# A change to a kernel

A Trainium2 kernel in raw Bass. Each change is traced through the code before it is run; then its result is given, and at the end why.

## The inputs

From the reference program:

~~~python
kernel_name = 'mk_gnn_resnorm_d4_gnn_r8_40c523'
~~~

The reference program's inputs, by name, type and shape:

~~~text
x: float32 [6250, 96]
src: int32 [106250]
dst: int32 [106250]
edge_attr_96: float32 [106250, 96]
edge_weight: float32 [106250]
L0_gnn_Wq: float32 [96, 96]
L0_gnn_bq: float32 [96]
L0_gnn_Wk: float32 [96, 96]
L0_gnn_bk: float32 [96]
L0_gnn_We: float32 [96, 96]
L0_gnn_be: float32 [96]
L0_gnn_Wv: float32 [96, 96]
L0_gnn_bv: float32 [96]
L1_gnn_W_self1: float32 [96, 96]
L1_gnn_W_neigh1: float32 [96, 96]
L1_gnn_W_pool: float32 [96, 96]
L1_gnn_b_pool: float32 [96]
L1_gnn_W_self2: float32 [96, 96]
L1_gnn_W_neigh2: float32 [96, 96]
L1_gnn_g1: float32 [96]
L1_gnn_beta1: float32 [96]
L1_gnn_g2: float32 [96]
L1_gnn_beta2: float32 [96]
L2_gnn_weight: float32 [96, 96]
L2_gnn_bias: float32 [96]
L3_gnn_W: float32 [96, 96]
L3_gnn_bias: float32 [96]
L3_gnn_gamma: float32 [96]
L3_gnn_beta: float32 [96]
~~~

## The kernel

This version passes the check below. Parts that the changes do not touch are left out, as marked.

~~~python
from contextlib import ExitStack
import concourse.bass as bass
from concourse import mybir
P = 128
TQ = 4
QE = TQ * P
GQ = 4
GP = GQ // 2
CT = 4
CN = CT * P
HEADS = 8
RJ = 8
PARTS = 3
LN_EPS = 1e-5
BN_EPS = 1e-5
BN_DIM = 6
ALU = mybir.AluOpType
ACT = mybir.ActivationFunctionType
F32 = mybir.dt.float32
BF16 = mybir.dt.bfloat16
I32 = mybir.dt.int32
AX_X = mybir.AxisListType.X
def node_tiles(n):
    return -(-n // P)
def q_tiles(n):
    return -(-(n + P) // P)
def edge_tiles(e):
    return -(-e // (P * TQ * GQ)) * TQ * GQ
def wait(eng, sem, value):
    if isinstance(value, int) and value <= 0:
        return
    if isinstance(sem, Signal):
        eng.wait_ge(sem.sem, value + sem.base)
    else:
        eng.wait_ge(sem, value)
def counts(done):
    return done.sem if isinstance(done, Signal) else done
class Signal:
    def __init__(self, sem, base):
        self.sem, self.base = sem, base
class Steps:
    def __init__(self, eng, sem, pin):
        self.eng, self.sem, self.n, self.pin = eng, sem, 0, pin
    def did(self, ins):
        ins.then_inc(self.sem, 1)
        self.n += 1
    def settle(self):
        self.eng.wait_ge(self.sem, self.n)
def gnn_kernel(nc, N, E, dims, a):
    F = dims["F"]
    NT, QT, ET = node_tiles(N), q_tiles(N), edge_tiles(E)
    NP, NPQ, EP = NT * P, QT * P, ET * P
    NQ, NG = ET // TQ, ET // TQ // GQ
    NC = -(-NT // CT)
    QC = -(-QT // CT)
    RP = ET // RJ
    D = F // HEADS
    F1 = F + 1
    KV, PAIR = 2 * F, 2 * F
    SC = F + HEADS
    AGG = SC + 1
    ACC = NP + QE
    assert RP <= P and F % 32 == 0 and AGG <= P
    def tiles_of(c, n=NT):
        return range(c * CT, min(n, (c + 1) * CT))
    def upper(c):
        return sum(len(tiles_of(m)) > 2 for m in range(c + 1))
    def valid(c):
        return min(N, (c + 1) * CN) - c * CN
    def ready(c):
        left = N - min(N, (c + 1) * CN)
        return -(-(E - left) // QE) - 1
    TAIL = ready(0) // GQ
    assert TAIL > 14
    def ripe(slot, lag):
        return [c for c in range(NC) if ready(c) + lag == slot]
    ctx = ExitStack()
    with ctx:
        def sb(name, shape, dt=F32):
            return ctx.enter_context(nc.sbuf_tensor(name, shape, dt))
        def sem(name):
            return ctx.enter_context(nc.semaphore(name))
        def sems(name, n):
            return [sem(f"{name}{m}") for m in range(n)]
        def dram(name, shape, dt=F32):
            return nc.dram_tensor(name, shape, dt, kind="Internal").ap()
# ... lines 87 to 93 left out
        deg_row = dram("deg_row", (NT, P))
        ident = sb("ident", [P, P])
        iota_s = sb("iota_s", [P, P])
        iota_col = sb("iota_col", [P, 1])
        ones = sb("ones", [P, P])
# ... lines 99 to 152 left out
        def carve(words):
            nonlocal at
            at += words
            return first_only[:, at - words:at]
# ... lines 157 to 173 left out
        W = RJ * P
        prep = [spare[:, at + m * W:at + (m + 1) * W] for m in range(3)]
        assert at + 3 * W + ET + 2 * NQ <= 2 * NP
        QB = 4
# ... lines 178 to 193 left out
        bank = [ctx.enter_context(nc.psum_tensor(f"bank{n}", [P, 512], F32)) for n in range(8)]
# ... lines 195 to 198 left out
        def quad(b, w):
            return b[:, 0:TQ * w].rearrange("p (j f) -> p j f", j=TQ)
        def over(v, n):
            return v.rearrange("p (t o) -> p t o", o=1).to_broadcast([P, v.shape[-1], n])
        iota_over = iota.rearrange("p (o e) -> p o e", o=1).to_broadcast([P, TQ, P])
        iota_over_hi = bank[7][:, 0:NT].rearrange("p (o e) -> p o e", o=1).to_broadcast([P, TQ, NT])
        made, made_col = sem("made"), sem("made_col")
        ready_v, ready_p = sem("ready_v"), sem("ready_p")
# ... lines 207 to 229 left out
            def __init__(self, n):
                self.n = n
                self.same_done, self.agg_done, self.held, self.copied = (Signal(x, n * NQ) for x in edge_sems)
                self.rows = n * NG * 16 * TQ
# ... lines 234 to 252 left out
        QUERIES = 6
        PREP = 16
        assert QC - QUERIES <= PREP - 8 and NC <= PREP - 2 and PREP % GQ == 0
        def query(q):
            return q + QUERIES if isinstance(q, int) and q + QUERIES < QC else None
        block = ctx.enter_context(nc.Block())
        def rolled(eng, body, parts):
            for lo, hi, _, kind in parts:
                for i in range(lo, hi):
                    body(i, kind)
        PLAIN = [(0, 1, False, True), (1, TAIL, True, True), (TAIL, NG, False, True)]
        FIRST = [(0, PREP // GQ, False, True), (PREP // GQ, TAIL, True, True), (TAIL, NG, False, True)]
        SIDE = NT // GQ
        WITH_SIDE = [(0, 1, False, True), (1, SIDE, True, True), (SIDE, SIDE + 1, False, True),
                     (SIDE + 1, TAIL, True, False), (TAIL, NG, False, False)]
        def side_tile(q, kind):
            return kind and (not isinstance(q, int) or q < NT)
        def static(q):
            return isinstance(q, int)
        NODES = "targets are sorted node numbers, and every node has an edge"
        LATE = NQ - TAIL * GQ - 1
        COUNT = -(-LATE // GQ)
        COUNTED = [(0, COUNT, False, True), (COUNT, TAIL, True, True), (TAIL, NG, False, True)]
        def count_of(q, k):
            if not static(q):
                return [(q, q + LATE, (k + LATE) % 2)]
            if q < LATE:
                return [(q, 2 * q, 0), (NQ - LATE + q, 2 * q + 1, 1)]
            return [(q, q + LATE, (q + LATE) % 2)] if q < NQ - LATE else []
        def chunk(t, c):
            return t[0:F, c * CN:c * CN + len(tiles_of(c)) * P]
        def rows_of(t, c, lo, hi):
            n = len(tiles_of(c))
            return t.rearrange("(t p) w -> p t w", p=P)[:, c * CT:c * CT + n, lo:hi]
        def pair_row(t, g):
            return t.rearrange("(g h) e -> g (h e)", h=2)[bass.ds(g, 1), :]
        def by_row(t):
            return t.rearrange("(p j) e -> p (j e)", j=RJ)
        def load_attr(sp, g, h):
            sp.dma_start(attr[0:F, 2 * h:2 * h + 2, :], a["attr_cols"][:, bass.ds(g * (2 * QE), 2 * QE)]).then_inc(attr_in[h], 16)
        def load_rank(sp, g, h):
            sp.dma_start(rank_row[:, 2 * h:2 * h + 2, :], pair_row(rank_rows, g).to_broadcast([P, 2 * QE])).then_inc(rank_in[h], 16)
        def load_keep(sp, g, h):
            sp.dma_start(keep_row[:, 2 * h:2 * h + 2, :], pair_row(keep_rows, g).to_broadcast([F, 2 * QE])).then_inc(keep_in[h], 16)
        def store_query(sp, c):
            n = len(tiles_of(c, QT))
            wait(sp, q_split, c + 1)
            sp.dma_start(q_table.rearrange("(t p) w -> p t w", p=P)[:, c * CT:c * CT + n, :],
                         q_all[:, c % QB, 0:n, :]).then_inc(q_outs[c % QB], 16)
        def load_windows(sp, q, k):
            if static(q):
                c = min(q, QC - 1)
                wait(sp, q_outs[c % QB], (c // QB + 1) * 16)
            _, first = nc.values_load_multi_w_load_instructions(starts[0:1, bass.ds(q * TQ, TQ)], engines=[sp.engine],
                                                                min_val=0, max_val=NPQ - P, skip_runtime_bounds_check_because=NODES)
            for j in range(TQ):
                sp.dma_start(q_win[:, k, j, :], q_table[bass.ds(first[j], P), :]).then_inc(win_in[k], 16)
        def store_pair(sp, c):
            n = len(tiles_of(c))
            wait(sp, a_x, c + 1)
            sp.dma_start(rows_of(pair_table, c, 0, F), x_nodes[:, c * CT:c * CT + n, :]).then_inc(x_outs[c % 2], 16)
            wait(sp, a_relu, c + 1)
            sp.dma_start(rows_of(pair_table, c, F, PAIR), half[:, c % 2, 0:n, :]).then_inc(relu_outs[c % 2], 16)
        def store_h(sp, c):
            wait(sp, d_table, c + 1)
            sp.dma_start(rows_of(h_table, c, 0, F), half[:, c % 2, 0:len(tiles_of(c)), :]).then_inc(d_outs[c % 2], 16)
        def store_out(sp, c):
            wait(sp, e_table, c + 1)
            n = len(tiles_of(c))
            sp.dma_start(a["out"][:, c * CT:c * CT + n, :], half[:, c % 2, 0:n, :]).then_inc(e_outs[c % 2], 16)
        @block.sync
        def _(sp):
            edges = (0, CN, 4 * CN, 7 * CN, 10 * CN, NPQ)
            def load_x(m):
                sp.dma_start(x_cols[0:F, edges[m]:edges[m + 1]], a["x_cols"][:, edges[m]:edges[m + 1]]).then_inc(x_in[m], 16)
# ... lines 328 to 330 left out
            def load_between(c):
# ... lines 332 to 338 left out
                if c == 3:
                    sp.dma_start(first_b, a["tile_first"].to_broadcast([P, ET])).then_inc(s_cols, 16)
                if c == 4:
                    sp.dma_start(rank_col[:].bitcast(I32), a["dst_cols"]).then_inc(s_cols, 16)
                if c == 5:
                    sp.dma_start(quad_i[:, 0, :], a["quad_first"].to_broadcast([P, NQ])).then_inc(s_quads, 16)
                    sp.dma_start(quad_i[:, 1, :], a["quad_before"].to_broadcast([P, NQ])).then_inc(s_quads, 16)
                if c == 6:
                    wait(sp, ranked, 1)
                    sp.dma_start(by_row(rank_rows), rank_b).then_inc(rows_out, 16)
                    sp.dma_start(beta[:], a["L3_gnn_beta"].rearrange("(o f) -> o f", o=1).to_broadcast([P, F])).then_inc(s_beta, 16)
                if c == 8:
                    wait(sp, ready_v, 5)
# ... lines 352 to 362 left out
            for h in range(GP):
                load_rank(sp, h, h)
            for q in range(GQ):
                store_query(sp, q)
                load_windows(sp, q, q)
            for c in range(GQ, QUERIES):
                store_query(sp, c)
            sp.dma_start(weights[:, 4 * F:11 * F], a["weights"][:, 4 * F:11 * F]).then_inc(s_rows, 16)
            sp.dma_start(bn_par[:], a["columns"]).then_inc(s_rows, 16)
            sp.dma_start(ib_t[:, F:F1], a["L3_gnn_bias"].rearrange("(f o) -> f o", o=1)).then_inc(s_rows, 16)
            sp.dma_start(gamma[:], a["L3_gnn_gamma"].rearrange("(o f) -> o f", o=1).to_broadcast([F1, F])).then_inc(s_rows, 16)
            sp.dma_start(rhs_u[F:F1, 0:F], a["L2_gnn_bias"].rearrange("(o f) -> o f", o=1)).then_inc(s_rows, 16)
            def first_pass(i, kind):
                for h in range(GP):
                    g = i * GP + h
                    if not (static(i) and i == NG - 1):
                        for k in (2 * h, 2 * h + 1):
                            c = query(i * GQ + k if static(i) else i)
                            if c is not None:
                                store_query(sp, c)
                        wait(sp, q_done, g * 2 + 2)
                        load_attr(sp, g + GP, h)
                        load_rank(sp, g + GP, h)
                        for k in (2 * h, 2 * h + 1):
                            load_windows(sp, i * GQ + GQ + k, k)
                        if static(i) and 0 < g < PREP // 2:
                            for c in (2 * g - 2, 2 * g - 1):
                                if c < NC:
                                    here = slice(c * CT, c * CT + len(tiles_of(c)))
                                    sp.dma_start(x_nodes[:, here, :], a["x_nodes"][:, here, :]).then_inc(s_nodes, 16)
                        if static(i) and g == 1:
                            sp.dma_start(rank_last[:].bitcast(I32), a["dst_next"]).then_inc(s_next, 16)
                        if static(i) and g == PREP // 2 - 4:
                            for b in range(QB):
                                wait(sp, q_outs[b], 16 * len(range(b, QC, QB)))
                            sp.dma_start(edge_2, by_row(a["dst_tiles"])).then_inc(s_again, 16)
                            sp.dma_start(prev_i, by_row(a["dst_before"])).then_inc(s_again, 16)
                        if static(i) and g == PREP // 2 - 1:
                            wait(sp, ranked, 2)
                            sp.dma_start(by_row(keep_rows), keep_b).then_inc(keep_out, 16)
                    if static(i):
                        for slot in (2 * g, 2 * g + 1):
                            for c in ripe(slot, 2):
                                store_pair(sp, c)
            rolled(sp, first_pass, FIRST)
            for slot in (NQ, NQ + 1):
                for c in ripe(slot, 2):
                    store_pair(sp, c)
            wait(sp, deg_copied, 1)
            sp.dma_start(deg_row, deg_t[:]).then_inc(deg_out, 16)
            sp.wait_ge(keep_out, 16)
            load_keep(sp, 0, 0)
            load_keep(sp, 1, 1)
            wait(sp, deg_out, 16)
            sp.dma_start(r_wide, deg_row.rearrange("(o t) p -> o (t p)", o=1).to_broadcast([F, NP])).then_inc(deg_in_wide, 16)
            def second_pass(i, kind):
                for h in range(GP):
                    g = i * GP + h
                    if not (static(i) and i == NG - 1):
                        wait(sp, scan_done, g * 2 + 2)
                        load_keep(sp, g + GP, h)
            rolled(sp, second_pass, COUNTED)
            for c in range(NC):
                wait(sp, c_table, c + 1)
                sp.dma_start(rows_of(ci_table, c, 0, F), half[:, c % 2, 0:len(tiles_of(c)), :]).then_inc(c_outs[c % 2], 16)
            sp.dma_start(weight_col[:], a["weight_cols"]).then_inc(s_weight, 16)
            for slot in range(NQ + 2):
                for c in ripe(slot, 2):
                    store_h(sp, c)
            for slot in range(NQ + 3):
                for c in ripe(slot, 3):
                    store_out(sp, c)
            for b in range(2):
                wait(sp, e_outs[b], 16 * len(range(b, NC, 2)))
        def edge_pass_pool(pool, table, width, freed):
            for q in range(NQ):
                k = q % GQ
                wait(pool, freed, q - GQ + 1)
                for j in range(TQ):
                    t = q * TQ + j
                    pool.indirect_dma_start(rows[:, k, j, 0:width], None, table,
                                            bass.IndirectOffsetOnAxis(ap=src_idx[:, t:t + 1], axis=0)).then_inc(rows_in[k], 16)
        @block.gpsimd
        def _(pool):
            pool.memset(ident[:], 0.0).then_inc(made, 1)
            pool.wait_ge(made, 1)
            pool.affine_select(out=ident[:], in_=ident[:], compare_op=ALU.not_equal, fill=1.0, base=0,
                               pattern=[[-1, P]], channel_multiplier=1).then_inc(made, 1)
            pool.iota(iota_s[:], [[1, P]], base=0, channel_multiplier=0, allow_small_or_imprecise_dtypes=True).then_inc(made_col, 1)
            pool.iota(iota_col[:], [[0, 1]], base=0, channel_multiplier=1, allow_small_or_imprecise_dtypes=True).then_inc(made_col, 1)
            pool.wait_ge(made_col, 2)
            for n, (tile, value) in enumerate(((x_cols[F:F1, 4 * CN:NPQ], 1.0), (msg[:, :, :, SC:AGG], 1.0), (acc[:, 3 * CT * KV:ACC], 0.0), (x_turn[F:F1, :], 1.0))):
                wait(pool, ready_p, n)
                pool.memset(tile, value).then_inc(ready_p, 1)
            pool.wait_ge(ready_p, 4)
            pool.wait_ge(s_src, 16)
            for b in range(3):
                wait(pool, kv_outs[b], 16 * len(range(b, NC, 3)))
            edge_pass_pool(pool, kv_table, KV, msg_done)
            for b in range(2):
                wait(pool, x_outs[b], 16 * len(range(b, NC, 2)))
                wait(pool, relu_outs[b], 16 * len(range(b, NC, 2)))
            edge_pass_pool(pool, pair_table, PAIR, passes[1].agg_done)
            for c in range(NC):
                wait(pool, c_both, c + 1)
                pool.tensor_scalar(chunk(acc_max, c), chunk(acc, c), 0.0, -0.99, ALU.min, ALU.mult).then_inc(c_slope, 1)
                wait(pool, c_slope, c + 1)
                pool.tensor_tensor(chunk(acc, c), chunk(acc, c), chunk(acc_max, c), ALU.add).then_inc(c_leak, 1)
            for b in range(2):
                wait(pool, c_outs[b], 16 * len(range(b, NC, 2)))
            edge_pass_pool(pool, ci_table, F, passes[2].agg_done)
            for b in range(2):
                wait(pool, d_outs[b], 16 * len(range(b, NC, 2)))
            edge_pass_pool(pool, h_table, F, passes[3].agg_done)
        @block.tensor
        def _(pe):
            pe.wait_ge(s_kv, 16)
            for c in range(NC):
                for m, lo in enumerate((0, 1, 4, 7, 10)):
                    if c == lo:
                        pe.wait_ge(x_in[m], 16)
                pe.wait_ge(ready_v, 2 if c == 0 else 3)
                if c == 4:
                    pe.wait_ge(ready_p, 1)
                wait(pe, kv_act, c - 1)
                wait(pe, kv_dve, upper(c - 2))
                for m, t in enumerate(tiles_of(c)):
                    mm = pe.matmul(bank[2 * (c % 2) + m // 2][:, (m % 2) * KV:(m % 2 + 1) * KV], x_cols[:, t * P:(t + 1) * P],
                                   w_kv, start=True, stop=True)
                mm.then_inc(kv_mm, 1)
            pe.wait_ge(s_weights, 16)
            def queries(c):
                wait(pe, q_scaled, c - 1)
                for m, t in enumerate(tiles_of(c, QT)):
                    mm = pe.matmul(bank[5 + c % 2][:, m * F:(m + 1) * F], x_cols[:, t * P:(t + 1) * P], w_q, start=True, stop=True)
                mm.then_inc(q_mm, 1)
            for c in range(QUERIES):
                queries(c)
            pe.wait_ge(kv_act, NC)
            pe.wait_ge(kv_dve, upper(NC - 1))
            def turn_weights():
                pe.wait_ge(made, 2)
                pe.wait_ge(prep_done, 1)
                pe.wait_ge(s_rows, 16 * 5)
                pe.wait_ge(s_beta, 16)
                pe.wait_ge(q_scaled, QC)
                pe.transpose(bank[6][0:F, 0:F1], w_2, ident[0:F1, 0:F1])
                pe.matmul(bank[5][0:F, 0:F], center[:], w_3, start=True, stop=True).then_inc(turned_w, 1)
            def fold_weights():
                pe.wait_ge(copied_w, 1)
                pe.matmul(bank[6][0:F1, 0:F], w2_t[:], w3_c[:], start=True, stop=True)
                pe.matmul(bank[6][0:F1, F:2 * F], ib_t[:], center[:], start=True, stop=True).then_inc(prod_w, 1)
            def offsets(q):
                _, at = nc.values_load_multi_w_load_instructions(offs[0:1, bass.ds(q * TQ, TQ)], engines=[pe.engine],
                                                                 min_val=0, max_val=QE - P, skip_runtime_bounds_check_because=NODES)
                return at
            def window(out, nrow, at, left, right):
                for j in range(TQ):
                    here = bass.ds(at[j], P) if j else slice(0, P)
                    mm = pe.matmul(out[0:nrow, here], left(j), right(j), start=(j == 0), stop=(j == TQ - 1), skip_group_check=True)
                return mm
            s0 = passes[0]
            def factors(q, i, k, js):
                if 0 in js:
                    wait(pe, attr_in[k // 2], (i + 1) * 16)
                    wait(pe, msg_done, q - 1)
                    wait(pe, pick_done, q + 1)
                    wait(pe, win_in[k], (i + 1) * 16 * TQ)
                for j in js:
                    pe.matmul(quad(bank[k % 2], F)[:, j, :], attr[:, k, j * P:(j + 1) * P], w_e, start=True, stop=True)
                    for m in range(PARTS):
                        mm = pe.matmul(quad(bank[2 + k % 2], F)[:, j, :], pick[:, k % 2, j * P:(j + 1) * P],
                                       q_win[:, k, j, m * F:(m + 1) * F], start=(m == 0), stop=(m == PARTS - 1))
                if TQ - 1 in js:
                    mm.then_inc(q_done, 1)
            def aggregate0(q, k):
                at = offsets(q)
                wait(pe, same0_ready, q + 1)
                wait(pe, msg_done, q + 1)
                wait(pe, s0.copied, q)
                window(bank[4], AGG, at, lambda j: msg[:, k % 2, j, :], lambda j: same[:, k % 2, j, :]).then_inc(s0.agg_done.sem, 1)
            same0_ready = s0.same_done
            def turn_sums(c):
                wait(pe, s0.copied, ready(c) + 1)
                wait(pe, a_sum, c)
                pe.wait_ge(rhs_done, 1)
                for m, t in enumerate(tiles_of(c)):
                    tr = pe.transpose(bank[5][:, m * AGG:(m + 1) * AGG], acc[0:AGG, t * P:(t + 1) * P], ident[0:AGG, 0:AGG])
                tr.then_inc(a_turned, 1)
            def turn_x(c):
                wait(pe, a_x, c + 1)
                wait(pe, a_relu, c)
                for m, t in enumerate(tiles_of(c)):
                    tr = pe.transpose(bank[6][0:F, m * P:(m + 1) * P], x_nodes[:, t, :], ident[:])
                tr.then_inc(a_turned_x, 1)
            def pool_x(c):
                wait(pe, a_cols, c + 1)
                for m, t in enumerate(tiles_of(c)):
                    mm = pe.matmul(bank[6][:, m * F:(m + 1) * F], x_turn[:, t * P:(t + 1) * P], w_pool, start=True, stop=True)
                mm.then_inc(a_pool, 1)
            pe.wait_ge(offs_done, 2)
            pe.wait_ge(ready_v, 6)
            factors(0, 0, 0, range(TQ))
            def first_pass(i, kind):
                for k in range(GQ):
                    q = i * GQ + k
                    if not (static(q) and q == 0):
                        aggregate0(q - 1, (k - 1) % GQ)
                    sums = ripe(q, 1) if static(q) else []
                    late = ripe(q, 2) if static(q) else []
                    for c in sums:
                        turn_sums(c)
                    more = not (static(q) and q == NQ - 1)
                    ahead = (q + 1, i if k < GQ - 1 else i + 1, (k + 1) % GQ)
                    if more:
                        factors(*ahead, range(2))
                    for c in late:
                        turn_x(c)
                    if more:
                        factors(*ahead, range(2, TQ))
                    for c in late:
                        pool_x(c)
                    if query(q) is not None:
                        queries(query(q))
                    if static(q) and q == QC - QUERIES:
                        turn_weights()
                    if static(q) and q == QC - QUERIES + 1:
                        fold_weights()
            rolled(pe, first_pass, FIRST)
            aggregate0(NQ - 1, GQ - 1)
            for slot in (NQ, NQ + 1):
                for c in ripe(slot, 1):
                    turn_sums(c)
                for c in ripe(slot, 2):
                    turn_x(c)
                    pool_x(c)
            pe.wait_ge(deg_done, 1)
            pe.transpose(bank[5][0:NT, 0:P], r_deg, ident[:]).then_inc(deg_turned, 1)
            s1 = passes[1]
            def turn_rows(q, i, k):
                wait(pe, rows_in[k], s1.rows + (i + 1) * 16 * TQ)
                wait(pe, scan_done, q - 1)
                for j in range(TQ):
                    tr = pe.transpose(bank[k % 2][0:F, j * P:(j + 1) * P], rows[:, k, j, F:PAIR], ident[:])
                tr.then_inc(turn_done, 1)
            def back(q, k):
                wait(pe, scan_done, q + 1)
                wait(pe, peak_done, q)
                for j in range(TQ):
                    mm = pe.matmul(quad(bank[3], F)[:, j, :], scanned[:, k % 2, j * P:(j + 1) * P], w_n2, start=True, stop=True)
                mm.then_inc(back_done, 1)
            def sums(q, k):
                at = offsets(q)
                wait(pe, s1.same_done, q + 1)
                wait(pe, s1.copied, q)
                window(bank[2], F, at, lambda j: rows[:, k, j, 0:F], lambda j: same[:, k % 2, j, :]).then_inc(s1.agg_done.sem, 1)
            def count(q, k):
                for _, n, half_of in count_of(q, k):
                    wait(pe, hot_done, n + 1)
                    for j in range(TQ):
                        mm = pe.matmul(hist, hot_lo[:, half_of, j, :], hot_hi[:, half_of, j, :], start=(static(n) and n == 0 and j == 0),
                                       stop=(static(n) and n == NQ - 1 and j == TQ - 1), skip_group_check=True)
                    mm.then_inc(hist_done, 1)
            def select(q, k):
                at = offsets(q)
                wait(pe, peak_done, q + 1)
                wait(pe, last_done, q + 1)
                wait(pe, max_copied, q)
                window(bank[4], F, at, lambda j: peak[:, j, :], lambda j: last[:, k % 2, j, :]).then_inc(sel_done, 1)
            def norm_first(c):
                here = slice(c * CN, c * CN + len(tiles_of(c)) * P)
                out = bank[5][0:F, 0:len(tiles_of(c)) * P]
                wait(pe, b_mean, c + 1)
                wait(pe, b_copy, 2 * c)
                pe.matmul(out, w_s1, x_turn[0:F, here], start=True, stop=False)
                pe.matmul(out, w_n1, acc[0:F, here], start=False, stop=True).then_inc(b_mm, 1)
            def norm_second(c):
                here = slice(c * CN, c * CN + len(tiles_of(c)) * P)
                out = bank[5][0:F, 0:len(tiles_of(c)) * P]
                wait(pe, max_copied, ready(c) + 1)
                wait(pe, b_copy, 2 * c + 1)
                pe.matmul(out, w_s2, x_turn[0:F, here], start=True, stop=False)
                pe.matmul(out, ident[0:F, 0:F], acc_max[0:F, here], start=False, stop=True).then_inc(b_mm, 1)
            def second_pass(i, kind):
                for k in range(GQ):
                    q = i * GQ + k
                    behind = not (static(q) and q == 0)
                    turn_rows(q, i, k)
                    if behind:
                        back(q - 1, (k - 1) % GQ)
                    if static(q):
                        for c in ripe(q, 2):
                            norm_first(c)
                    sums(q, k)
                    count(q, k)
                    if behind:
                        select(q - 1, (k - 1) % GQ)
                    if static(q):
                        for c in ripe(q, 2):
                            norm_second(c)
            rolled(pe, second_pass, COUNTED)
            back(NQ - 1, GQ - 1)
            select(NQ - 1, GQ - 1)
            for slot in (NQ, NQ + 1):
                for c in ripe(slot, 2):
                    norm_first(c)
                    norm_second(c)
            for c in range(NC):
                wait(pe, c_leak, c + 1)
                wait(pe, c_act, c - 3)
                for m, t in enumerate(tiles_of(c)):
                    tr = pe.transpose(bank[(0, 1, 5, 6)[c % 4]][:, m * F:(m + 1) * F], acc[0:F, t * P:(t + 1) * P], ident[0:F, 0:F])
                tr.then_inc(c_turned, 1)
            def spread(s, q, i, k):
                at = offsets(q)
                wait(pe, s.same_done, q + 1)
                wait(pe, rows_in[k], s.rows + (i + 1) * 16 * TQ)
                wait(pe, s.copied, q - 1)
                window(bank[2 + 2 * (k % 2)], F, at, lambda j: rows[:, k, j, 0:F], lambda j: same[:, k % 2, j, :]).then_inc(s.agg_done.sem, 1)
            pair_of_banks = ((bank[0], bank[1]), (bank[5], bank[6]))
            def products(c, nrow, rhs, freed, done):
                wait(pe, freed, c - 1)
                for m, t in enumerate(tiles_of(c)):
                    mm = pe.matmul(pair_of_banks[c % 2][m // 2][:, (m % 2) * 2 * F:(m % 2 + 1) * 2 * F], acc[0:nrow, t * P:(t + 1) * P],
                                   rhs[:], start=True, stop=True)
                mm.then_inc(done, 1)
            s2 = passes[2]
            pe.wait_ge(ones_row, 1)
            def third_pass(i, kind):
                for k in range(GQ):
                    q = i * GQ + k
                    if side_tile(q, kind):
                        wait(pe, u_x, q + 1)
                        wait(pe, u_done, q)
                        pe.transpose(bank[3][0:F, 0:P], x_two[:, k % 2, :], ident[:]).then_inc(u_turned, 1)
                    if static(q):
                        for c in ripe(q, 1):
                            wait(pe, s2.copied, ready(c) + 1)
                            products(c, F, rhs_4, d_sum, d_mm)
                    spread(s2, q, i, k)
                    if side_tile(q, kind):
                        wait(pe, u_cols, q + 1)
                        pe.matmul(bank[3][:, P:P + 2 * F], x_two_t[:, k % 2, :], rhs_u[:], start=True, stop=True).then_inc(u_mm, 1)
            rolled(pe, third_pass, WITH_SIDE)
            for c in ripe(NQ, 1):
                wait(pe, s2.copied, ready(c) + 1)
                products(c, F, rhs_4, d_sum, d_mm)
            s3 = passes[3]
            pe.wait_ge(ones_row, 2)
            def fourth_pass(i, kind):
                for k in range(GQ):
                    q = i * GQ + k
                    if static(q):
                        for c in ripe(q, 1):
                            wait(pe, s3.copied, ready(c) + 1)
                            products(c, F1, rhs_5, e_sum, e_mm)
                    spread(s3, q, i, k)
            rolled(pe, fourth_pass, PLAIN)
            for c in ripe(NQ, 1):
                wait(pe, s3.copied, ready(c) + 1)
                products(c, F1, rhs_5, e_sum, e_mm)
        @block.scalar
        def _(act):
            for c in range(NC):
                n = min(2, len(tiles_of(c)))
                wait(act, kv_mm, c + 1)
                wait(act, kv_outs[c % 3], c // 3 * 16)
                act.copy(kv_out[:, c % 3, 0:n, :], bank[2 * (c % 2)][:, 0:n * KV].rearrange("p (t w) -> p t w", t=n)).then_inc(kv_act, 1)
            def queries(c):
                n = len(tiles_of(c, QT))
                wait(act, q_mm, c + 1)
                wait(act, q_split, c - 1)
                wait(act, q_outs[c % QB], c // QB * 16)
                src = bank[5 + c % 2][:, 0:n * F].rearrange("p (t w) -> p t w", t=n)
                act.mul(q_full[:, c % 2, 0:n, :], src, float(D) ** -0.5)
                act.mul(q_all[:, c % QB, 0:n, 0:F], src, float(D) ** -0.5).then_inc(q_scaled, 1)
            def middles(c):
                n = len(tiles_of(c, QT))
                wait(act, q_rest, c + 1)
                act.copy(q_all[:, c % QB, 0:n, F:2 * F], q_full[:, c % 2, 0:n, :]).then_inc(q_mid, 1)
            act.wait_ge(rows_out, 16)
            for c in range(QUERIES):
                queries(c)
                if c > 0:
                    middles(c - 1)
            def copy_weights():
                act.wait_ge(turned_w, 1)
                act.copy(w2_t[:], bank[6][0:F, 0:F1])
                act.copy(rhs_u[0:F, F:2 * F], bank[5][0:F, 0:F])
                act.copy(w3_c[:], bank[5][0:F, 0:F]).then_inc(copied_w, 1)
            def copy_folded():
                act.wait_ge(prod_w, 1)
                act.copy(rhs_4[:, F:2 * F], bank[6][0:F, 0:F])
                act.copy(rhs_4[:, 0:F], w_2[0:F, :])
                act.copy(rhs_u[F:F1, F:2 * F], bank[6][F:F1, 0:F])
                act.copy(rhs_5[:, 0:F], bank[6][0:F1, F:2 * F]).then_inc(rhs_done, 1)
            def spread(q, k, dst, nrow, src, part, summed, held, copied):
                first = nc.values_load(starts[0:1, bass.ds(q * TQ, 1)], engines=[act.engine], min_val=0, max_val=N,
                                       skip_runtime_bounds_check_because=NODES)
                wait(act, copied, q)
                act.mul(part[0:nrow, k % 2:k % 2 + 1], dst[0:nrow, bass.ds(first, 1)], cont[0:nrow, bass.ds(q, 1)]).then_inc(counts(held), 1)
                wait(act, summed, q + 1)
                act.copy(dst[0:nrow, bass.ds(first + 1, QE - 1)], src[0:nrow, 1:QE])
                wait(act, held, q + 1)
                act.activation(dst[0:nrow, bass.ds(first, 1)], src[0:nrow, 0:1], ACT.Identity,
                               bias=part[0:nrow, k % 2:k % 2 + 1]).then_inc(counts(copied), 1)
            s0 = passes[0]
            act.wait_ge(s_first, 16)
            act.wait_ge(offs_done, 2)
            act.wait_ge(ready_p, 4)
            act.wait_ge(ready_v, 6)
            def spread0(q, k):
                spread(q, k, acc, AGG, bank[4], part_sum, s0.agg_done, s0.held, s0.copied)
            def root(c, var, done, of=None, out=None):
                n = len(tiles_of(c))
                wait(act, var, c + 1)
                act.activation((dev if out is None else out)[:, c % 2, 0:n], (moments if of is None else of)[:, c % 2, 0:n, 1], ACT.Sqrt,
                               bias=eps[:, 0:1]).then_inc(counts(done), 1)
            def node_x(c):
                wait(act, a_scale, c + 1)
                for m, t in enumerate(tiles_of(c)):
                    ins = act.activation(x_nodes[:, t, :], h_new[:, c % 2, m, :], ACT.Identity,
                                         bias=small[:, c % 2, 1, m:m + 1], scale=small[:, c % 2, 0, m:m + 1])
                ins.then_inc(a_x, 1)
            def node_cols(c):
                n = len(tiles_of(c))
                wait(act, a_turned_x, c + 1)
                act.copy(x_turn[0:F, c * CN:c * CN + n * P], bank[6][0:F, 0:n * P]).then_inc(a_cols, 1)
            def node_relu(c):
                n = len(tiles_of(c))
                wait(act, a_pool, c + 1)
                wait(act, relu_outs[c % 2], c // 2 * 16)
                act.activation(half[:, c % 2, 0:n, :], bank[6][:, 0:n * F].rearrange("p (t w) -> p t w", t=n), ACT.Relu).then_inc(a_relu, 1)
            def nodes1(slot):
                mine = ripe(slot, 2)
                for c in mine:
                    node_x(c)
                for c in ripe(slot, 1):
                    root(c, a_var, a_dev)
                for c in mine:
                    node_cols(c)
                    node_relu(c)
            def first_pass(i, kind):
                for k in range(GQ):
# ... lines 807 to 813 left out
                    if static(q):
                        nodes1(q)
                        if q < QC - QUERIES + 1:
                            middles(q + QUERIES - 1)
                        if query(q) is not None:
                            queries(query(q))
                        if q == QC - QUERIES:
                            copy_weights()
                        if q == QC - QUERIES + 1:
                            copy_folded()
            rolled(act, first_pass, FIRST)
# ... lines 825 to 832 left out
            def peaks(q):
                wait(act, back_done, q + 1)
                wait(act, sel_done, q)
                act.copy(peak, quad(bank[3], F)).then_inc(peak_done, 1)
            def keep_part(c, second):
                wait(act, b_mm, 2 * c + 1 + second)
                act.copy(chunk(acc_max if second else acc, c), bank[5][0:F, 0:len(tiles_of(c)) * P]).then_inc(b_copy, 1)
# ... lines 840 to 867 left out
            def shifted(c):
                act.activation(chunk(acc_max, c), chunk(acc_max, c), ACT.Identity, bias=bn_a[:, 6:7], scale=bn_a[:, 1:2]).then_inc(c_part, 1)
            def table3(c):
                wait(act, c_scale, c + 1)
                wait(act, c_outs[c % 2], c // 2 * 16)
                for m, t in enumerate(tiles_of(c)):
                    ins = act.activation(half[:, c % 2, m, :], x_nodes[:, t, :], ACT.Identity,
                                         bias=small[:, c % 2, 1, m:m + 1], scale=small[:, c % 2, 0, m:m + 1])
                ins.then_inc(c_table, 1)
            AHEAD = 3
# ... lines 878 to 887 left out
            def tile_row(t, q):
                return t[:, bass.ds(q, 1), :].rearrange("p o f -> p (o f)")
            def nodes4(slot):
                for c in ripe(slot, 1):
                    root(c, d_var, d_dev)
                for c in ripe(slot, 2):
                    wait(act, d_scale, c + 1)
                    wait(act, d_outs[c % 2], c // 2 * 16)
                    for m, t in enumerate(tiles_of(c)):
                        ins = act.mul(half[:, c % 2, m, :], xu[:, t, F:2 * F], r_all[:, t:t + 1])
                    ins.then_inc(d_table, 1)
# ... lines 899 to 919 left out
            def nodes5(slot):
                for c in ripe(slot, 3):
                    wait(act, e_scale, c + 1)
                    wait(act, e_outs[c % 2], c // 2 * 16)
                    for m, t in enumerate(tiles_of(c)):
                        ins = act.activation(half[:, c % 2, m, :], h_new[:, c % 2, m, :], ACT.Identity,
                                             bias=small[:, c % 2, 1, m:m + 1], scale=small[:, c % 2, 0, m:m + 1])
                    ins.then_inc(e_table, 1)
                for c in ripe(slot, 1):
                    root(c, e_var, e_dev)
                for c in ripe(slot, 2):
                    root(c, e_var_2, e_dev_2, moments_2, dev_2)
            def fourth_pass(i, kind):
                for k in range(GQ):
                    q = i * GQ + k
                    if side_tile(q, kind):
                        wait(act, v_plus, q + 1)
                        act.activation(tile_row(x_nodes, q), x_plus[:, k % 2, :], ACT.Identity,
                                       bias=s_all[:, bass.ds(q, 1)]).then_inc(v_done, 1)
                    spread(q, k, acc, F, bank[2 + 2 * (k % 2)], part_sum, s3.agg_done, s3.held, s3.copied)
                    if static(q):
                        nodes5(q)
# ... lines 942 to 945 left out
        def _(dve):
# ... lines 947 to 950 left out
            def rest(c):
                n = len(tiles_of(c, QT))
                wait(dve, q_scaled, c + 1)
                dve.tensor_tensor(q_full[:, c % 2, 0:n, :], q_full[:, c % 2, 0:n, :], q_all[:, c % QB, 0:n, 0:F], ALU.subtract).then_inc(q_rest, 1)
            def split(c):
                n = len(tiles_of(c, QT))
                wait(dve, q_mid, c + 1)
                dve.tensor_tensor(q_all[:, c % QB, 0:n, 2 * F:3 * F], q_full[:, c % 2, 0:n, :], q_all[:, c % QB, 0:n, F:2 * F], ALU.subtract).then_inc(q_split, 1)
            def edge_rows():
                dve.wait_ge(s_edges, 16)
                by_tile = edge_i.rearrange("p (j e) -> p j e", j=RJ)
                dve.tensor_tensor(rank_b.rearrange("p (j e) -> p j e", j=RJ), by_tile, by_tile[:, :, 0:1].to_broadcast([RP, RJ, P]),
                                  ALU.subtract).then_inc(ranked, 1)
            def edge_columns():
                dve.wait_ge(s_cols, 32)
                st.did(dve.tensor_tensor(rank_col[:], rank_col[:].bitcast(I32), first_b, ALU.subtract))
                st.settle()
                dve.wait_ge(s_first, 16)
                dve.wait_ge(s_quads, 32)
                by_quad = starts[:].rearrange("o (q t) -> o q t", t=TQ)
                dve.tensor_tensor(offs[:].rearrange("o (q t) -> o q t", t=TQ), by_quad, by_quad[:, :, 0:1].to_broadcast([1, NQ, TQ]),
                                  ALU.subtract).then_inc(offs_done, 1)
                dve.tensor_tensor(cont[:], quad_i[:, 0, :], quad_i[:, 1, :], ALU.is_equal).then_inc(offs_done, 1)
            def constants():
                dve.wait_ge(made, 2)
                dve.wait_ge(made_col, 2)
                dve.wait_ge(s_beta, 16)
                dve.tensor_copy(iota, iota_s[:])
                dve.tensor_copy(beta_row, beta[:])
                dve.tensor_copy(ib_t[:, 0:F], ident[0:F, 0:F])
                dve.tensor_copy(rhs_u[0:F, 0:F], ident[0:F, 0:F])
                st.did(dve.tensor_scalar(center[:], ident[0:F, 0:F], -1.0 / F, None, ALU.add))
                st.settle()
                dve.sem_inc(prep_done, 1)
# ... lines 985 to 1002 left out
            dve.memset(bank[4][:], 0.0).then_inc(ready_v, 1)
            for c in range(QUERIES):
                rest(c)
                if c > 0:
# ... lines 1007 to 1039 left out
            def one_hot(out, base, values, q, n):
                return dve.tensor_tensor(out, base, over(values[:, bass.ds(q * TQ, TQ)], n), ALU.is_equal)
            s0 = passes[0]
            def picks(q, i, k):
                wait(dve, rank_in[k // 2], (i + 1) * 16)
                wait(dve, q_done, q - 1)
                dve.tensor_scalar(pick[:, k % 2, :], rank_row[:, k, :], iota_col[:, 0:1], None, ALU.is_equal).then_inc(pick_done, 1)
            def heads(t):
                return t.rearrange("p j (h d) -> p j h d", h=HEADS)
            def moments_of(c, tiles, done):
                for m in range(len(tiles)):
                    ins = dve.bn_stats(stats[:, c % 2, m, :], tiles[m])
                st.did(ins)
                st.settle()
                for m in range(len(tiles)):
                    ins = dve.bn_aggr(moments[:, c % 2, m, :], stats[:, c % 2, m, :])
                ins.then_inc(counts(done), 1)
            def norm_of(c, root, r, s):
                n = len(tiles_of(c))
                wait(dve, root, c + 1)
                st.did(dve.reciprocal(r, dev[:, c % 2, 0:n]))
                st.settle()
                if s is not None:
                    st.did(dve.scalar_tensor_tensor(out=s, in0=moments[:, c % 2, 0:n, 0], scalar=-1.0, in1=r, op0=ALU.mult, op1=ALU.mult))
                    st.settle()
            def nodes1(c):
# ... lines 1066 to 1076 left out
                st.did(dve.tensor_tensor(heads(turned[:, :, 0:F]), heads(turned[:, :, 0:F]),
                                         z_inv[:, 0:n, :].rearrange("p t (h o) -> p t h o", o=1).to_broadcast([P, n, HEADS, D]), ALU.mult))
                wait(dve, a_x, c - 1)
                st.settle()
# ... lines 1081 to 1084 left out
            def scale1(c):
                n = len(tiles_of(c))
                wait(dve, a_x, c - 1)
                norm_of(c, a_dev, small[:, c % 2, 0, 0:n], small[:, c % 2, 1, 0:n])
                dve.sem_inc(a_scale, 1)
            def first_pass(i, kind):
                for k in range(GQ):
# ... lines 1092 to 1109 left out
                    dve.tensor_tensor(heads(msg[:, k % 2, :, 0:F]), heads(rows[:, k, :, F:KV]),
                                      weight_of[k % 2].rearrange("p j (h o) -> p j h o", o=1).to_broadcast([P, TQ, HEADS, D]),
                                      ALU.mult).then_inc(msg_done, 1)
                    if static(q):
                        if q < QC - QUERIES + 1:
                            split(q + QUERIES - 1)
                        if query(q) is not None:
                            rest(query(q))
                        if PREP - 8 <= q < PREP - 4:
                            ends(q - PREP + 8)
                        if PREP - 4 <= q < PREP:
                            sources(q - PREP + 4)
                        for c in ripe(q, 1):
                            nodes1(c)
# ... lines 1124 to 1139 left out
            def means(c):
                wait(dve, s1.copied, ready(c) + 1)
                wait(dve, deg_in_wide, 16)
                dve.tensor_tensor(chunk(acc, c), chunk(acc, c), chunk(r_wide, c), ALU.mult).then_inc(b_mean, 1)
            def node_stats(c):
                wait(dve, b_copy, 2 * c + 2)
                dve.bn_stats(bn_stat[:, 0, c, :], acc[0:F, c * CN:c * CN + valid(c)])
                dve.bn_stats(bn_stat[:, 1, c, :], acc_max[0:F, c * CN:c * CN + valid(c)]).then_inc(b_stat, 1)
            def hots(q, k):
                for of, n, half_of in count_of(q, k):
                    wait(dve, hist_done, n - 1)
                    one_hot(hot_lo[:, half_of], iota_over, src_lo, of, P)
                    one_hot(hot_hi[:, half_of], iota_over_hi, src_hi, of, NT).then_inc(hot_done, 1)
# ... lines 1153 to 1198 left out
            def scale3(c):
                n = len(tiles_of(c))
                here = slice(c * CT, c * CT + n)
                norm_of(c, c_dev, r_all[:, here], s_all[:, here])
                wait(dve, c_table, c - 1)
                dve.tensor_tensor(small[:, c % 2, 0, 0:n], r_all[:, here], c_out[:, here], ALU.mult)
                dve.tensor_tensor(small[:, c % 2, 1, 0:n], s_all[:, here], c_out[:, here], ALU.mult).then_inc(c_scale, 1)
            def both(c):
                wait(dve, c_part, c + 1)
                dve.scalar_tensor_tensor(out=chunk(acc, c), in0=chunk(acc, c), scalar=bn_a[:, 0:1], in1=chunk(acc_max, c),
                                         op0=ALU.mult, op1=ALU.add).then_inc(c_both, 1)
# ... lines 1210 to 1229 left out
            def nodes4(c):
                tiles = tiles_of(c)
                wait(dve, u_done, NT)
                wait(dve, d_mm, c + 1)
                for m, t in enumerate(tiles):
                    b = (bank[0], bank[1], bank[5], bank[6])[2 * (c % 2) + m // 2][:, (m % 2) * 2 * F:(m % 2 + 1) * 2 * F]
                    ins = dve.scalar_tensor_tensor(out=xu[:, t, :], in0=b, scalar=c_in[:, t:t + 1], in1=xu[:, t, :], op0=ALU.mult, op1=ALU.add)
                st.did(ins)
                st.settle()
                dve.sem_inc(d_sum, 1)
                moments_of(c, [xu[:, t, 0:F] for t in tiles], d_var)
            def scale4(c):
                here = slice(c * CT, c * CT + len(tiles_of(c)))
                norm_of(c, d_dev, r_all[:, here], s_all[:, here])
                dve.sem_inc(d_scale, 1)
            def third_pass(i, kind):
                for k in range(GQ):
                    q = i * GQ + k
                    wait(dve, s2.agg_done, q - 1)
                    one_hot(same[:, k % 2], iota_over, rank_col, q, P).then_inc(s2.same_done.sem, 1)
                    if static(q):
                        for c in ripe(q, 2):
                            scale4(c)
                        for c in ripe(q, 1):
                            nodes4(c)
# ... lines 1255 to 1261 left out
            def centred(c):
                return [(bank[0], bank[1], bank[5], bank[6])[2 * (c % 2) + m // 2][:, (m % 2) * 2 * F:(m % 2 + 1) * 2 * F]
                        for m in range(len(tiles_of(c)))]
            def nodes5(c):
                wait(dve, v_done, NT)
                wait(dve, e_mm, c + 1)
                moments_of(c, [b[:, 0:F] for b in centred(c)], e_var)
# ... lines 1269 to 1285 left out
            def scale5(c):
                n = len(tiles_of(c))
                wait(dve, e_dev_2, c + 1)
                wait(dve, e_table, c - 1)
                st.did(dve.reciprocal(small[:, c % 2, 0, 0:n], dev_2[:, c % 2, 0:n]))
                st.settle()
                dve.scalar_tensor_tensor(out=small[:, c % 2, 1, 0:n], in0=moments_2[:, c % 2, 0:n, 0], scalar=-1.0,
                                         in1=small[:, c % 2, 0, 0:n], op0=ALU.mult, op1=ALU.mult).then_inc(e_scale, 1)
            def nodes5_at(slot):
                for c in ripe(slot, 3):
                    scale5(c)
                for c in ripe(slot, 2):
                    sum5(c)
                for c in ripe(slot, 1):
                    nodes5(c)
            def fourth_pass(i, kind):
                for k in range(GQ):
                    q = i * GQ + k
                    wait(dve, s3.agg_done, q - 1)
                    for j in range(TQ):
                        at = bass.ds(q * TQ + j, 1)
                        ins = dve.tensor_scalar(same[:, k % 2, j, :], iota_s[:], rank_col[:, at], weight_col[:, at], ALU.is_equal, ALU.mult)
                    ins.then_inc(s3.same_done.sem, 1)
                    if side_tile(q, kind):
# ... lines 1310 to 1318 left out
_MATRICES = [('L0_gnn_Wk', 'L0_gnn_bk'), ('L0_gnn_Wv', 'L0_gnn_bv'), ('L0_gnn_Wq', 'L0_gnn_bq'), ('L0_gnn_We', 'L0_gnn_be'),
             ('L1_gnn_W_pool', 'L1_gnn_b_pool'), ('L2_gnn_weight', 'L2_gnn_bias'), ('L1_gnn_W_self1', None),
             ('L1_gnn_W_self2', None), ('L1_gnn_W_neigh1', None), ('L1_gnn_W_neigh2', None), ('L3_gnn_W', None)]
_COLUMNS = ['L1_gnn_g1', 'L1_gnn_g2', 'L1_gnn_beta1', 'L1_gnn_beta2']
_ROWS = ['L2_gnn_bias', 'L3_gnn_bias', 'L3_gnn_gamma', 'L3_gnn_beta']
# ... lines 1324 to 1331 left out
    def padded(v, rows, value):
        out = np.full((rows,) + v.shape[1:], value, v.dtype)
        out[:v.shape[0]] = v
        return out
    xp = padded(x, qt * P, 0)
    dp = padded(dst, et * P, n)
    before = np.full((et * P,), -1, dst.dtype)
    before[1:] = dp[:-1]
    after = np.full((et * P,), -1, dst.dtype)
# ... lines 1341 to 1360 left out
def kernel(**inputs):
    import concourse.bacc as _bacc
    from concourse.bass_utils import run_bass_kernel_spmd as _run
    nc = _bacc.Bacc("TRN2", target_bir_lowering=False, num_devices=1)
    n, e, f, arrays = laid_out(inputs)
    args = {name: nc.dram_tensor("in_" + name, v.shape, mybir.dt.from_np(v.dtype), kind="ExternalInput").ap()
            for name, v in arrays.items()}
    nt = node_tiles(n)
    args["out"] = nc.dram_tensor("out", (P, nt, f), F32, kind="ExternalOutput").ap()
    gnn_kernel(nc, n, e, {"F": f}, args)
    got = _run(nc, [{"in_" + name: v for name, v in arrays.items()}], core_ids=[0]).results[0]["out"]
    return got.transpose(1, 0, 2).reshape(nt * P, f)[:n]
~~~

## The check

Each version is built for the chip and then run in the instruction-level simulator with its race detector on. The run must end, and the outputs must be finite and agree with the reference within bounds. A version can fail by a data race, a semaphore race, a deadlock, NaN or inf, wrong values, a read of memory that it has not written, or a refusal by the build. The simulator fills memory that was never written with NaN and refuses most reads of bytes that still belong to an earlier tile.

## Change 1, to the kernel above

~~~diff
--- before.py
+++ after.py
@@ -560,6 +560,9 @@
                 for m, t in enumerate(tiles_of(c)):
                     mm = pe.matmul(bank[6][:, m * F:(m + 1) * F], x_turn[:, t * P:(t + 1) * P], w_pool, start=True, stop=True)
                 mm.then_inc(a_pool, 1)
+            def keep_busy(q):
+                if QC - QUERIES + 2 <= q < ready(0):
+                    pe.matmul(bank[6][:], ident[:], iota_s.rearrange("p (o e) -> p o e", o=1).to_broadcast([P, TQ, P]), start=True, stop=True)
             pe.wait_ge(offs_done, 2)
             pe.wait_ge(ready_v, 6)
             factors(0, 0, 0, range(TQ))
@@ -588,6 +591,7 @@
                         turn_weights()
                     if static(q) and q == QC - QUERIES + 1:
                         fold_weights()
+                    keep_busy(q)
             rolled(pe, first_pass, FIRST)
             aggregate0(NQ - 1, GQ - 1)
             for slot in (NQ, NQ + 1):
~~~

### Trace

1. Hunk 1 adds `keep_busy(q)`: one fp32 matmul for `QC - QUERIES + 2 <= q < ready(0)`, reading `ident` and `iota_s`, writing all 512 columns of `bank[6]`, no `then_inc`, no wait. Hunk 2 calls it last in each PE `first_pass` trip.

2. Does it run at all? `assert TAIL > 14` gives `ready(0) >= 60`. `assert QC - QUERIES <= PREP - 8` gives a start of at most 10. Write q0 = QC - QUERIES. `rolled` uses a Python `range`, so every q is an integer. The matmul is issued at q0+2, q0+3, up to ready(0)-1, at least 50 times.

3. Are the operands legal? The stationary is 128x128, and the moving broadcast is [128, 4, 128], 512 columns. The output is 512 fp32 words, 2 KiB, exactly one bank. The Trainium skill's PSUM page allows one bank per matmul, so the size fits. `iota_s.rearrange` is called on the tensor rather than on `iota_s[:]`; the code shows no rule against it.

4. Are the operands written first? `turn_weights` at q0 has `pe.wait_ge(made, 2)`, after the `affine_select` on `ident`, and `pe.wait_ge(prep_done, 1)`. DVE reaches `dve.sem_inc(prep_done, 1)` only after `dve.wait_ge(made_col, 2)`, so both iota writes are finished. Reads of `ident` and `iota_s` are covered; both remain in use later (`iota_s[:]` in the fourth pass).

5. Who else holds `bank[6]`? `queries(c)` writes it for odd c; the last call, c = QC-1, is at q0-1. ACT's readers end at `q_scaled` = QC, and `turn_weights` waits `pe.wait_ge(q_scaled, QC)`. Those reads are closed. `turn_weights` writes `bank[6]` at q0; `copy_weights` reads it and increments `copied_w`, on which `fold_weights` waits. Closed too.

6. `fold_weights` at q0+1 writes `bank[6][0:F1, 0:2F]` and increments `prod_w`. ACT's `copy_folded` waits `prod_w` and performs three reads of `bank[6]`, the last incrementing `rhs_done`. Which PE instruction waits on `rhs_done`? Only `turn_sums`: `pe.wait_ge(rhs_done, 1)`. It first runs at slot ready(0)+1, after the last `keep_busy`. The first dummy, at q0+2, has no direct wait on those reads.

7. Does an indirect wait cover it? Between `fold_weights` and the dummy, PE issues `aggregate0(q0+1)`, then `factors(q0+3)`. The first waits `same0_ready` q0+2, `msg_done` q0+2 and `s0.copied` q0+1. Value q0+1 of `copied` means `spread0(0..q0)` has finished, not `spread0(q0+1)`.

8. Where does `spread0(q0)` sit against `copy_folded`? ACT lines 807 to 813 are left out, but they precede the `if static(q)` block. In that block `root(c, a_var, a_dev)` at ready(c)+1 needs sums turned after `s0.copied` ready(c)+1; the middle of `nodes1` is left out. So `spread0(q-1)` belongs no later than the top of trip q. Hence `copied` = q0+1 can be reached in ACT trip q0+1, ahead of `copy_folded`, and gives no order.

9. `msg_done` = q0+2 is DVE's message for q0+1. What it takes from ACT for that q would likewise be issued before the tail of trip q0+1. `factors(q0+3)` also waits `msg_done` q0+2, `attr_in`, `win_in` and `pick_done` q0+4. `picks(q0+3)` itself waits only `rank_in` and `q_done` q0+2. Its place in DVE's left-out lines 1092 to 1109 is unseen; if it followed a wait on ACT's trip q0+2 it would order things, but no printed line establishes that.

10. What does the overlap touch? PE writes all 128 partitions and 512 columns of the bank that ACT reads at 0:F1 and 0:2F. The skill's PSUM page says TensorE write against ScalarE read in one bank and quadrant collides, with wrong reads. `rhs_4`, `rhs_u` and `rhs_5` could also pick up iota values.

11. Other trips: later dummies repeat on one bank in PE order. `turn_x` writes `bank[6]` at ready(0)+2, and matmuls complete in program order on PE. `start=True` leaves nothing to accumulate, and every later group in the bank starts afresh. No semaphore count changes, so no hang arises.

12. Weighing: the dummy at q0+2 against `copy_folded` is the one exposed pair, since PE awaits `rhs_done` only at ready(0)+1. Wrong values would come second to the detector. The forecast is a data race on `bank[6]`, with some doubt from the left-out DVE and ACT lines.

Verdict before the run: it fails with a data race (chance of passing: 27 in 100).

### Result

The version failed with a data race.

~~~text
PsumBankConflict: PSUM bank conflict (core 0): PE WRITE(bank6) and the earlier Activation READ(bank6) both use PSUM bank 6, partitions 0-31, and nothing orders them: the earlier instruction is Activation instruction #101 and engine PE is only synchronized with Activation instructions through #97.
Prior Instruction I-56004 : ACT TensorCopy out=[dt.float32@rhs_5_set:[[192, 97], [1, 96]]] in=[dt.float32@bank6_set+96:[[512, 97], [1, 96]]]  update:S[rhs_done]++1
Current Instruction I-18578 :  PE Matmult out=[dt.float32@bank6_set:[[512, 128], [1, 512]]] in=[dt.float32@iota_s_set:[[128, 128], [0, 4], [1, 128]], dt.float32@ident_set:[[128, 128], [1, 128]]] start_tensor_calc=True stop_tensor_calc=True tile_size=(128, 128) tile_position=(0, 0) 
~~~

## Trying a fix

Steps 6 and 12 found this: the PE `Matmult` into `bank6` is the dummy, and Activation #101, updating `rhs_done`, is the last copy of `copy_folded`. PE is synchronized only through #97. The dummy must wait for `rhs_done`, which follows all three bank reads.

~~~diff
--- before.py
+++ after.py
@@ -563,4 +563,5 @@
             def keep_busy(q):
                 if QC - QUERIES + 2 <= q < ready(0):
+                    pe.wait_ge(rhs_done, 1)
                     pe.matmul(bank[6][:], ident[:], iota_s.rearrange("p (o e) -> p o e", o=1).to_broadcast([P, TQ, P]), start=True, stop=True)
             pe.wait_ge(offs_done, 2)
~~~

The last copy of `copy_folded` raises `rhs_done`, so each dummy then follows every printed ACT read of `bank[6]`. ACT gets there from `prod_w`, issued one PE trip earlier, so a cycle looks unlikely. Repeating the wait alters no count, and `turn_sums` already uses the same one. The remaining risk is a left-out ACT or DVE line that uses this bank, or that makes ACT need a later PE trip; printed code suggests neither. Chance of passing: 90 in 100.

The patched version passed the check.

The pass confirms that a wait on `rhs_done` before the first dummy suffices in the simulator; the patched version was not run on a chip. It cures the fault and keeps all the dummies, but the first one, and the PE work behind it, can no longer start before `copy_folded` has finished. The forecast says "follows every printed ACT read of `bank[6]`"; `node_cols` and `node_relu` read it later, behind PE's `turn_x` and `pool_x`.

## Why change 1 failed

The rule that decides the case is in the Trainium skill's PSUM page: accesses by two engines to one bank and quadrant must be ordered. Before the change, `turn_sums` waited on `rhs_done` before `turn_x` next wrote `bank[6]`. A chip could be harmed: the page gives an error and wrong reads on a collision, and an early dummy would leave iota values in folded weights. Whether that timing occurs was not tested.

The trace in hindsight. Steps 6 to 8 decided it, and they hold: PE awaits `rhs_done` only in `turn_sums`, and `s0.copied` at `QC - QUERIES + 1` stops short of `copy_folded`. The counts of steps 2 and 9 hold as well: a start of at most 10, at least 50 dummies, and `factors` waiting on `pick_done` at q0+4.

Step 8 placed `spread0(q-1)` by inference from left-out ACT lines, and step 9 left open an order through left-out DVE lines. The failing run shows that neither path supplies the missing order. Step 3's doubt about `iota_s.rearrange` closes too, since the message prints the matmul as built and the patched version keeps it.

To carry over. When a filler matmul is added that overwrites a PSUM bank, find the earlier accesses to that bank by other engines and check that a wait, direct or through another engine, orders them before the filler. A wait that stands only before the bank's next original writer is too late.
